# A change to a kernel

A Trainium2 kernel in Tile. Each change is traced through the code before it is run; then its result is given, and at the end why.

## The reference

~~~python
import numpy as np
import jax
import jax.numpy as jnp
def _softmax(x, axis=-1):
    return jax.nn.softmax(x, axis=axis)
def _gelu(x):
    return jax.nn.gelu(x, approximate=True)
def _silu(x):
    return jax.nn.silu(x)
def _sigmoid(x):
    return jax.nn.sigmoid(x)
def _layernorm(x, axis=-1, eps=1e-05):
    m = jnp.mean(x, axis=axis, keepdims=True)
    v = jnp.var(x, axis=axis, keepdims=True)
    return (x - m) / jnp.sqrt(v + eps)
def _scatter_add(tgt, idx, src, axis=0):
    return tgt.at[idx].add(src)
def _segment_sum(src, seg, n):
    return jax.ops.segment_sum(src, seg, n)
kernel_name = 'mk_adaln_d1_jaxref_r8_f3fc06'
def setup_inputs(seed: int=0):
    np.random.seed(seed)
    _w = jnp.asarray
    def _L0_attn_setup():
        import jax, jax.numpy as jnp
        import numpy as np
        D = 128
        M = 16
        H = D // M
        EPS = 1e-05
        def _rmsnorm(x, w, eps=EPS):
            var = jnp.mean(jnp.square(x), axis=-1, keepdims=True)
            return x * jax.lax.rsqrt(var + eps) * w
        key = jax.random.key(seed)
        ks = jax.random.split(key, 5)
        B, T = (4, 128)
        x = jax.random.normal(ks[0], (B, T, D), dtype=jnp.float32)
        norm_w = jnp.ones((D,), dtype=jnp.float32)
        s = 1.0 / np.sqrt(D)
        W_v = jax.random.uniform(ks[1], (D, D), dtype=jnp.float32, minval=-s, maxval=s)
        W_a = jax.random.uniform(ks[2], (H * M * (M + 1), D), dtype=jnp.float32, minval=-s, maxval=s)
        W_out = jax.random.uniform(ks[3], (D, D), dtype=jnp.float32, minval=-s, maxval=s)
        return {'x': x, 'norm_w': norm_w, 'W_v': W_v, 'W_a': W_a, 'W_out': W_out}
    _L0_attn_in = _L0_attn_setup()
    def _L0_ffn_setup():
        import jax, jax.numpy as jnp
        import numpy as np
        SWIGLU_ALPHA = 1.702
        SWIGLU_LIMIT = 7.0
        TOP_K = 4
        key = jax.random.key(seed)
        k = jax.random.split(key, 5)
        B, S, D, E, I = (2, 128, 128, 8, 256)
        return {'hidden_states': jax.random.normal(k[0], (B, S, D), dtype=jnp.float32), 'router_weight': jax.random.normal(k[1], (E, D), dtype=jnp.float32) * 0.02, 'router_bias': jnp.zeros((E,), dtype=jnp.float32), 'gate_up_proj': jax.random.normal(k[2], (E, 2 * I, D), dtype=jnp.float32) * 0.02, 'gate_up_proj_bias': jnp.zeros((E, 2 * I), dtype=jnp.float32), 'down_proj': jax.random.normal(k[3], (E, D, I), dtype=jnp.float32) * 0.02, 'down_proj_bias': jnp.zeros((E, D), dtype=jnp.float32)}
    _L0_ffn_in = _L0_ffn_setup()
    _L0_c = _w((lambda *s: np.random.randn(*s).astype(np.float32) * 0.05)(8, 128))
    _L0_wmod = _w((lambda *s: np.random.randn(*s).astype(np.float32) * 0.05)(128, 6 * 128) * 128 ** (-0.5))
    _d = {'L0_attn_x': _L0_attn_in['x'], 'L0_attn_norm_w': _L0_attn_in['norm_w'], 'L0_attn_W_v': _L0_attn_in['W_v'], 'L0_attn_W_a': _L0_attn_in['W_a'], 'L0_attn_W_out': _L0_attn_in['W_out'], 'L0_ffn_router_weight': _L0_ffn_in['router_weight'], 'L0_ffn_router_bias': _L0_ffn_in['router_bias'], 'L0_ffn_gate_up_proj': _L0_ffn_in['gate_up_proj'], 'L0_ffn_gate_up_proj_bias': _L0_ffn_in['gate_up_proj_bias'], 'L0_ffn_down_proj': _L0_ffn_in['down_proj'], 'L0_ffn_down_proj_bias': _L0_ffn_in['down_proj_bias'], 'L0_c': _L0_c, 'L0_wmod': _L0_wmod}
    _x0 = _d['L0_attn_x']
    _d['L0_attn_x'] = jax.random.normal(jax.random.fold_in(jax.random.key(seed), 1), (8, 512, 128), dtype=_x0.dtype)
    del _x0
    return _d
def reference(L0_attn_x, L0_attn_norm_w, L0_attn_W_v, L0_attn_W_a, L0_attn_W_out, L0_ffn_router_weight, L0_ffn_router_bias, L0_ffn_gate_up_proj, L0_ffn_gate_up_proj_bias, L0_ffn_down_proj, L0_ffn_down_proj_bias, L0_c, L0_wmod):
    def _L0_attn_ref(x, norm_w, W_v, W_a, W_out):
        import jax, jax.numpy as jnp
        import numpy as np
        D = 128
        M = 16
        H = D // M
        EPS = 1e-05
        def _rmsnorm(x, w, eps=EPS):
            var = jnp.mean(jnp.square(x), axis=-1, keepdims=True)
            return x * jax.lax.rsqrt(var + eps) * w
        B, T, _ = x.shape
        h = _rmsnorm(x, norm_w)
        v = (h @ W_v.T).reshape(B, T, H, M)
        gate_logits = (h @ W_a.T).reshape(B, T, H, M, M + 1)
        gates = jax.nn.softmax(gate_logits, axis=-1)
        a0 = gates[..., 0]
        A = gates[..., 1:]
        A_t = jnp.moveaxis(A, 1, 0)
        u_t = jnp.moveaxis(a0 * v, 1, 0)
        def step(state, inp):
            At, ut = inp
            new = jnp.einsum('bhij,bhj->bhi', At, state) + ut
            return (new, new)
        init = jnp.zeros((B, H, M), dtype=x.dtype)
        _, ys = jax.lax.scan(step, init, (A_t, u_t))
        h_out = jnp.moveaxis(ys, 0, 1).reshape(B, T, D)
        return x + h_out @ W_out.T
    def _L0_ffn_ref(hidden_states, router_weight, router_bias, gate_up_proj, gate_up_proj_bias, down_proj, down_proj_bias):
        import jax, jax.numpy as jnp
        import numpy as np
        SWIGLU_ALPHA = 1.702
        SWIGLU_LIMIT = 7.0
        TOP_K = 4
        B, S, D = hidden_states.shape
        E = router_weight.shape[0]
        x = hidden_states.reshape(-1, D)
        N = x.shape[0]
        logits = x @ router_weight.T + router_bias
        topk_logits, topk_idx = jax.lax.top_k(logits, TOP_K)
        topk_w = jax.nn.softmax(topk_logits.astype(jnp.float32), axis=-1)
        combine = jnp.zeros((N, E), dtype=jnp.float32)
        combine = combine.at[jnp.arange(N)[:, None], topk_idx].set(topk_w)
        gate_up = jnp.einsum('nd,ejd->nej', x, gate_up_proj) + gate_up_proj_bias
        gate, up = jnp.split(gate_up, 2, axis=-1)
        gate = jnp.minimum(gate, SWIGLU_LIMIT)
        up = jnp.clip(up, -SWIGLU_LIMIT, SWIGLU_LIMIT)
        act = (up + 1.0) * gate * jax.nn.sigmoid(SWIGLU_ALPHA * gate)
        out = jnp.einsum('nei,edi->ned', act, down_proj) + down_proj_bias
        y = jnp.einsum('ned,ne->nd', out, combine.astype(out.dtype))
        return y.reshape(B, S, D)
    x = L0_attn_x
    mod = (_silu(L0_c) @ L0_wmod).reshape(L0_c.shape[0], 6, 1, -1)
    sa, ca, ga, sb, cb, gb = (mod[:, 0], mod[:, 1], mod[:, 2], mod[:, 3], mod[:, 4], mod[:, 5])
    ga = (2 * (ga >= 0) - 1) * jnp.maximum(jnp.abs(ga), 0.25)
    gb = (2 * (gb >= 0) - 1) * jnp.maximum(jnp.abs(gb), 0.25)
    h = _layernorm(x, axis=-1) * (1 + ca) + sa
    x = x + ga * _L0_attn_ref(h, L0_attn_norm_w, L0_attn_W_v, L0_attn_W_a, L0_attn_W_out)
    h = _layernorm(x, axis=-1) * (1 + cb) + sb
    x = x + gb * _L0_ffn_ref(h, L0_ffn_router_weight, L0_ffn_router_bias, L0_ffn_gate_up_proj, L0_ffn_gate_up_proj_bias, L0_ffn_down_proj, L0_ffn_down_proj_bias)
    return x
_drawn_inputs = setup_inputs
def setup_inputs(seed=0):
    import zlib
    import numpy as np
    out = dict(_drawn_inputs(seed))
    spreads = {'L0_attn_norm_w': (1.0, 0.6),
     'L0_ffn_router_bias': (0.0, 0.8),
     'L0_ffn_gate_up_proj_bias': (0.0, 0.8),
     'L0_ffn_down_proj_bias': (0.0, 0.69)}
    factors = {'L0_attn_W_v': 7.575,
     'L0_attn_W_a': 8.0,
     'L0_attn_W_out': 7.306,
     'L0_ffn_router_weight': 6.153,
     'L0_ffn_gate_up_proj': 8.0,
     'L0_ffn_down_proj': 8.0}
    for name, (base, spread) in spreads.items():
        noise = np.random.default_rng([zlib.crc32(name.encode()), seed]).standard_normal(out[name].shape)
        drawn = base * np.exp(spread * noise) if base else spread * noise
        out[name] = jnp.asarray(drawn.astype(out[name].dtype))
    for name, factor in factors.items():
        out[name] = (out[name] * factor).astype(out[name].dtype)
    return out
~~~

## The kernel

This version passes the check below.

~~~python
import math
from contextlib import ExitStack
import concourse.bass as bass
import concourse.tile as tile
from concourse import mybir
from concourse.masks import make_identity
from concourse._compat import with_exitstack
F32 = mybir.dt.float32
AF = mybir.ActivationFunctionType
ALU = mybir.AluOpType
AX = mybir.AxisListType
P = 128
EPS = 1e-5
ALPHA = 1.702
LIMIT = 7.0
TOP_K = 4
SILU_MAX = ALPHA * LIMIT / (1.0 + math.exp(-ALPHA * LIMIT))
@with_exitstack
def adaln_block_kernel(
    ctx: ExitStack,
    tc: tile.TileContext,
    x: bass.AP,
    norm_w: bass.AP,
    wa_t: bass.AP,
    wv_t: bass.AP,
    wo_t: bass.AP,
    rw_t: bass.AP,
    r_bias: bass.AP,
    gu_t: bass.AP,
    gu_bias: bass.AP,
    dn_t: bass.AP,
    dn_bias: bass.AP,
    c_in: bass.AP,
    w_mod: bass.AP,
    out: bass.AP,
):
    nc = tc.nc
    B, T, D = x.shape
    H, M = 8, 16
    J = M + 1
    E = rw_t.shape[1]
    I = dn_t.shape[1]
    IC = I // P
    TQ = P // B
    NCH = T // (2 * TQ)
    CW = 2 * P
    NP = NCH * TQ
    NS = NCH // 2
    NW = 2 * CW
    GP = 2
    GW = GP * B
    NG = TQ // GP
    const = ctx.enter_context(tc.tile_pool(name="const", bufs=1))
    xs_p = ctx.enter_context(tc.tile_pool(name="xs", bufs=9))
    tok = ctx.enter_context(tc.tile_pool(name="tok", bufs=2))
    lg_p = ctx.enter_context(tc.tile_pool(name="lg", bufs=3))
    et_p = ctx.enter_context(tc.tile_pool(name="et", bufs=2))
    scan_p = ctx.enter_context(tc.tile_pool(name="scan", bufs=2))
    ffn_p = ctx.enter_context(tc.tile_pool(name="ffn", bufs=2))
    small = ctx.enter_context(tc.tile_pool(name="small", bufs=2))
    dram = ctx.enter_context(tc.tile_pool(name="dram", bufs=2, space=bass.MemoryType.DRAM))
    PS = bass.MemoryType.PSUM
    ps_s = ctx.enter_context(tc.tile_pool(name="ps_s", bufs=2, space=PS))
    ps_mm = ctx.enter_context(tc.tile_pool(name="ps_mm", bufs=2, space=PS))
    ps_gt = ctx.enter_context(tc.tile_pool(name="ps_gt", bufs=2, space=PS))
    ps_dn = ctx.enter_context(tc.tile_pool(name="ps_dn", bufs=1, space=PS))
    ps_misc = ctx.enter_context(tc.tile_pool(name="ps_misc", bufs=1, space=PS))
    def misc_psum(name):
        return ps_misc.tile([P, 512], F32, tag="misc", name=name)
    c_sb = const.tile([B, D], F32, name="c_sb")
    nc.sync.dma_start(c_sb, c_in)
    wmod_sb = ffn_p.tile([P, 6 * D], F32, tag="wB", name="wmod_sb", bufs=1)
    nc.scalar.dma_start(wmod_sb, w_mod)
    xs = {}
    def load_x(c):
        xs[c] = xs_p.tile([P, 2, D], F32, tag="x", name=f"x{c}")
        src = x.rearrange("b (c q k) d -> c k q b d", q=TQ, k=2)
        for k in range(2):
            nc.sync.dma_start(xs[c][:, k, :], src[c, k])
    load_x(0)
    load_x(1)
    nw_sb = const.tile([P, 1], F32, name="nw_sb")
    nc.sync.dma_start(nw_sb, norm_w)
    wav = const.tile([P, (J + 1) * P], F32, name="wav")
    wa_raw = lg_p.tile([P, P, J], F32, tag="L", name="wa_raw")
    nc.scalar.dma_start(wa_raw[:, : P // 2, :], wa_t[:, : P // 2 * J])
    nc.scalar.dma_start(wa_raw[:, P // 2 :, :], wa_t[:, P // 2 * J :])
    nc.scalar.dma_start(wav[:, J * P :], wv_t)
    load_x(2)
    wo_sb = const.tile([P, D], F32, name="wo_sb")
    nc.sync.dma_start(wo_sb, wo_t)
    rw_sb = const.tile([P, E], F32, name="rw_sb")
    nc.scalar.dma_start(rw_sb, rw_t)
    rb_sb = const.tile([P, E], F32, name="rb_sb")
    nc.scalar.dma_start(rb_sb, r_bias.to_broadcast([P, E]))
    gub_sb = const.tile([P, E, 2 * IC], F32, name="gub_sb")
    nc.scalar.dma_start(gub_sb, gu_bias.rearrange("p (e j) -> p e j", e=E))
    dnb_sb = const.tile([E, D], F32, name="dnb_sb")
    nc.scalar.dma_start(dnb_sb, dn_bias)
    gu_sb = const.tile([P, E, 2 * I], F32, name="gu_sb")
    nc.scalar.dma_start(gu_sb, gu_t.rearrange("p (e j) -> p e j", e=E))
    dn_sb = const.tile([P, E * IC, D], F32, name="dn_sb")
    nc.scalar.dma_start(dn_sb, dn_t.rearrange("e (ic p) d -> p (e ic) d", p=P))
    ident = const.tile([P, P], F32, name="ident")
    make_identity(nc, ident)
    same = const.tile([P, P], F32, name="same")
    nc.gpsimd.memset(same, 1.0)
    same3 = same.rearrange("p (h k) -> p h k", k=M)
    nc.gpsimd.affine_select(
        out=same3, in_=same3, compare_op=ALU.is_ge, fill=0.0, base=0,
        pattern=[[-M, H], [0, M]], channel_multiplier=1,
    )
    nc.gpsimd.affine_select(
        out=same3, in_=same3, compare_op=ALU.is_ge, fill=0.0, base=M - 1,
        pattern=[[M, H], [0, M]], channel_multiplier=-1,
    )
    head = const.tile([H, P], F32, name="head")
    nc.gpsimd.memset(head, 1.0)
    head3 = head.rearrange("p (h k) -> p h k", k=M)
    nc.gpsimd.affine_select(
        out=head3, in_=head3, compare_op=ALU.is_equal, fill=0.0, base=0,
        pattern=[[-1, H], [0, M]], channel_multiplier=1,
    )
    state0 = const.tile([P, B], F32, name="state0")
    nc.gpsimd.memset(state0, 0.0)
    mhalf = const.tile([P, 2], F32, name="mhalf")
    nc.gpsimd.memset(mhalf, -0.5)
    lower = const.tile([P, E, E], F32, name="lower")
    nc.gpsimd.memset(lower, 1.0)
    nc.gpsimd.affine_select(
        out=lower, in_=lower, compare_op=ALU.is_gt, fill=0.0, base=0,
        pattern=[[1, E], [-1, E]], channel_multiplier=0,
    )
    mod = const.tile([P, 6, D], F32, name="mod")
    def modulation():
        sil = small.tile([B, D], F32, tag="sil", name="sil", bufs=1)
        nc.scalar.activation(sil, c_sb, AF.Silu)
        psil = misc_psum("psil")
        nc.tensor.transpose(psil[:, :B], sil, ident[:B, :B])
        silT = tok.tile([P, TQ, B], F32, tag="hn", name="silT")
        nc.vector.tensor_copy(silT, psil[:, :B].unsqueeze(1).to_broadcast([P, TQ, B]))
        for half in range(2):
            pmod = misc_psum(f"pmod{half}")
            nc.tensor.matmul(
                pmod[:, : 3 * D],
                silT.rearrange("p t b -> p (t b)"),
                wmod_sb[:, half * 3 * D : (half + 1) * 3 * D],
                start=True, stop=True,
            )
            m3 = mod[:, 3 * half : 3 * half + 3, :]
            nc.scalar.copy(m3.rearrange("p a d -> p (a d)"), pmod[:, : 3 * D])
            nc.vector.tensor_scalar(m3[:, 1, :], m3[:, 1, :], 1.0, None, ALU.add)
            sgn = tok.tile([P, D], F32, tag="sgn", name=f"sgn{half}", bufs=1)
            nc.vector.tensor_scalar(sgn, m3[:, 2, :], 0.0, 2.0, ALU.is_ge, ALU.mult)
            mag = tok.tile([P, D], F32, tag="mag", name=f"mag{half}", bufs=1)
            nc.vector.scalar_tensor_tensor(mag, m3[:, 2, :], -1.0, m3[:, 2, :], ALU.mult, ALU.max)
            nc.vector.tensor_scalar(mag, mag, 0.25, None, ALU.max)
            nc.vector.scalar_tensor_tensor(m3[:, 2, :], sgn, -1.0, mag, ALU.add, ALU.mult)
    def gate_weights(i):
        cols = slice(i * P // 2, (i + 1) * P // 2)
        nc.vector.tensor_copy(
            wav[:, : J * P].rearrange("p (j c) -> p j c", c=P)[:, :, cols],
            wa_raw[:, cols, :].rearrange("p c j -> p j c"),
        )
    ub1_sb = const.tile([P, E, IC], F32, name="ub1_sb")
    gb_sb = const.tile([P, E, IC], F32, name="gb_sb")
    def biases():
        nc.vector.tensor_scalar(ub1_sb, gub_sb[:, :, IC:], 1.0, None, ALU.add)
        nc.vector.tensor_scalar(gb_sb, gub_sb[:, :, :IC], ALPHA, None, ALU.mult)
    def mod_row(i):
        return mod[:, i, :].unsqueeze(1).to_broadcast([P, 2, D])
    todo = {}
    def at(slot, fn, *args, o=5):
        todo.setdefault((slot, o), []).append((fn, args))
    def ln_stats(d, src, tag):
        d["mv"] = small.tile([P, 2, 2], F32, tag="mv" + tag, name="mv" + tag)
        for k in range(2):
            st = small.tile([P, 6], F32, tag="st" + tag, name="st" + tag)
            nc.vector.bn_stats(st, src[:, k, :])
            nc.vector.bn_aggr(d["mv"][:, k, :], st)
        rs = small.tile([P, 2], F32, tag="rs" + tag, name="rs" + tag)
        nc.gpsimd.tensor_scalar(rs, d["mv"][:, :, 1], EPS, None, ALU.add)
        nc.gpsimd.tensor_tensor(rs, rs, mhalf, ALU.pow)
        d["rs"] = rs
    def ln_apply(d, dst, src, tag):
        nm = small.tile([P, 2], F32, tag="nm" + tag, name="nm" + tag)
        nc.vector.scalar_tensor_tensor(
            nm, d["mv"][:, :, 0], -1.0, d["rs"], ALU.mult, ALU.mult
        )
        for k in range(2):
            nc.scalar.activation(
                dst[:, k, :], src[:, k, :], AF.Identity,
                bias=nm[:, k : k + 1], scale=d["rs"][:, k : k + 1],
            )
    def ln_mod(dst, scale_i, shift_i):
        nc.gpsimd.tensor_tensor(dst, dst, mod_row(scale_i), ALU.mult)
        nc.gpsimd.tensor_tensor(dst, dst, mod_row(shift_i), ALU.add)
    G = {}
    def g_ln(c):
        G[c] = g = {}
        ln_stats(g, xs[c], "a")
    def g_h(c):
        g = G[c]
        g["h"] = tok.tile([P, 2, D], F32, tag="h", name=f"h{c}")
        ln_apply(g, g["h"], xs[c], "a")
    def g_mod(c):
        ln_mod(G[c]["h"], 1, 0)
    def g_sq(c):
        g = G[c]
        ms = small.tile([P, 2], F32, tag="ms", name=f"ms{c}")
        for k in range(2):
            sq = tok.tile([P, D], F32, tag="sq", name=f"sq{c}_{k}", bufs=1)
            nc.scalar.activation(sq, g["h"][:, k, :], AF.Square, accum_out=ms[:, k : k + 1])
        rr = small.tile([P, 2], F32, tag="rr", name=f"rr{c}")
        nc.gpsimd.tensor_scalar(rr, ms, 1.0 / D, EPS, ALU.mult, ALU.add)
        nc.gpsimd.tensor_tensor(rr, rr, mhalf, ALU.pow)
        g["rr"] = rr
    def g_hn(c):
        g = G[c]
        g["hn"] = tok.tile([P, 2, D], F32, tag="hn", name=f"hn{c}")
        for k in range(2):
            nc.scalar.activation(
                g["hn"][:, k, :], g["h"][:, k, :], AF.Copy, scale=g["rr"][:, k : k + 1]
            )
    def g_tr(c):
        g = G[c]
        ph = misc_psum(f"ph{c}")
        for k in range(2):
            nc.tensor.transpose(ph[:, k * P : (k + 1) * P], g["hn"][:, k, :], ident)
        g["hnT"] = tok.tile([P, CW], F32, tag="hnT", name=f"hnT{c}")
        nc.scalar.activation(g["hnT"], ph[:, :CW], AF.Copy, scale=nw_sb)
    def g_xg(c):
        g = G[c]
        nc.gpsimd.tensor_tensor(g["h"], g["h"], mod_row(2), ALU.mult)
        nc.gpsimd.tensor_tensor(xs[c], xs[c], g["h"], ALU.add)
    def g_mm(c, b):
        g = G[c]
        if b == 0:
            g["L"] = lg_p.tile([P, J + 1, CW], F32, tag="L", name=f"L{c}")
        pg = ps_mm.tile([P, 2, CW], F32, tag="mm", name=f"pg{c}_{b}")
        for jj in range(2):
            j = 2 * b + jj
            nc.tensor.matmul(
                pg[:, jj, :], wav[:, j * P : (j + 1) * P], g["hnT"], start=True, stop=True
            )
        nc.scalar.copy(g["L"][:, 2 * b : 2 * b + 2, :], pg)
    def half(p, i=None, n=1):
        w = P // n
        return slice(p * P + (i or 0) * w, p * P + ((i or 0) + 1) * w if i is not None else (p + 1) * P)
    def g_max(c, p, i):
        g = G[c]
        if p == 0 and i == 0:
            g["mx"] = tok.tile([P, CW], F32, tag="mx", name=f"mx{c}")
        cols = half(p, i, 2)
        nc.vector.tensor_reduce(
            g["mx"][:, cols], g["L"][:, :J, cols].rearrange("p j t -> p t j"), AX.X, ALU.max
        )
    JP = [(0, 9), (9, J)]
    def g_sub(c, p, i):
        g = G[c]
        j0, j1 = JP[i]
        e = g["L"][:, j0:j1, half(p)]
        nc.gpsimd.tensor_tensor(
            e, e, g["mx"][:, half(p)].unsqueeze(1).to_broadcast([P, j1 - j0, P]), ALU.subtract
        )
    def g_exp(c, p):
        e = G[c]["L"][:, :J, half(p)]
        nc.scalar.activation(e, e, AF.Exp)
    def g_sum(c, p, i):
        g = G[c]
        if p == 0 and i == 0:
            g["z"] = tok.tile([P, CW], F32, tag="z", name=f"z{c}")
        cols = half(p, i, 2)
        nc.vector.tensor_reduce(
            g["z"][:, cols], g["L"][:, :J, cols].rearrange("p j t -> p t j"), AX.X, ALU.add
        )
    def g_rec(c, p):
        z = G[c]["z"][:, half(p)]
        nc.vector.reciprocal(z, z)
    def g_norm(c, p, i):
        g = G[c]
        j0, j1 = JP[i]
        e = g["L"][:, j0:j1, half(p)]
        nc.gpsimd.tensor_tensor(
            e, e, g["z"][:, half(p)].unsqueeze(1).to_broadcast([P, j1 - j0, P]), ALU.mult
        )
        if i == 0:
            u = g["L"][:, 0, half(p)]
            nc.gpsimd.tensor_tensor(u, u, g["L"][:, J, half(p)], ALU.mult)
    def g_et(c, i0, n):
        g = G[c]
        if i0 == 0:
            g["U"] = et_p.tile([H, M, P], F32, tag="U", name=f"U{c}")
            nc.sync.dma_start(g["U"], g["L"][:, 0, half(0)])
            g["ET"] = et_p.tile([P, M, P], F32, tag="ET", name=f"ET{c}")
        for i in range(i0, i0 + n):
            nc.sync.dma_start(g["ET"][:, i, :], g["L"][i :: M, 1:J, half(0)])
    S = {}
    SV = {}
    state = {"s": state0}
    PR = {}
    def s_u(gr):
        c, r = divmod(gr, NG)
        S[gr] = ps_s.tile([P, (M + 1) * GW], F32, tag="S", name=f"S{gr}")
        nc.tensor.matmul(
            S[gr][:, : M * GW].rearrange("p (i w) -> p i w", w=GW),
            head, G[c]["U"][:, :, r * GW : (r + 1) * GW], start=True, stop=False,
            skip_group_check=True,
        )
    def s_even(n):
        c, q = divmod(n, TQ)
        pr = scan_p.tile([P, M, B], F32, tag="pr", name=f"pr{n}", bufs=3)
        nc.vector.tensor_tensor(
            pr, G[c]["ET"][:, :, q * B : (q + 1) * B],
            state["s"].unsqueeze(1).to_broadcast([P, M, B]), ALU.mult,
        )
        sl = n % GP
        nc.tensor.matmul(
            S[n // GP][:, : M * GW].rearrange("p (i w) -> p i w", w=GW)[:, :, sl * B : (sl + 1) * B],
            same, pr, start=False, stop=True, skip_group_check=True,
        )
    def s_odd(n):
        c, q = divmod(n, TQ)
        sl = n % GP
        bank = S[n // GP]
        sm = bank[:, : M * GW].rearrange("p (i w) -> p i w", w=GW)[:, :, sl * B : (sl + 1) * B]
        ed = G[c]["L"][:, :J, P + q * B : P + (q + 1) * B]
        nc.vector.tensor_tensor(ed[:, 1:, :], ed[:, 1:, :], sm, ALU.mult)
        s2 = bank[:, M * GW + sl * B : M * GW + (sl + 1) * B]
        nc.vector.tensor_reduce(s2, ed.rearrange("p j b -> p b j"), AX.X, ALU.add)
        state["s"] = s2
    HG = NG // 2
    def s_out(gr):
        hc, r = divmod(gr, HG)
        if r == 0:
            SV[hc] = scan_p.tile([P, M + 1, HG * GW], F32, tag="SV", name=f"SV{hc}")
        nc.scalar.copy(
            SV[hc][:, :, r * GW : (r + 1) * GW],
            S.pop(gr).rearrange("p (i w) -> p i w", w=GW),
        )
    A = {}
    def a_y(c, hf):
        if hf == 0:
            A[c] = {
                "yP": scan_p.tile([P, P], F32, tag="yP", name=f"yP{c}"),
                "yD": scan_p.tile([P, P], F32, tag="yD", name=f"yD{c}"),
            }
        sv = SV.pop(2 * c + hf)
        cols = slice(hf * P // 2, (hf + 1) * P // 2)
        nc.sync.dma_start(A[c]["yP"][:, cols], sv[::M, :M, :])
        nc.gpsimd.tensor_copy(A[c]["yD"][:, cols], sv[:, M, :])
    def a_mm(c):
        a = A[c]
        a["po"] = misc_psum(f"po{c}")
        for k, y in enumerate((a["yP"], a["yD"])):
            nc.tensor.matmul(
                a["po"][:, k * P : (k + 1) * P], y, wo_sb,
                start=True, stop=True,
            )
    def a_x1(c):
        a = A[c]
        t = tok.tile([P, 2, D], F32, tag="t", name=f"t{c}", bufs=1)
        nc.vector.tensor_tensor(
            t, a["po"][:, :CW].rearrange("p (k d) -> p k d", d=D), mod_row(2), ALU.mult
        )
        nc.gpsimd.tensor_tensor(xs[c], xs[c], t, ALU.add)
    def a_ln(c):
        ln_stats(A[c], xs[c], "b")
    def a_h(c):
        A[c]["h"] = tok.tile([P, 2, D], F32, tag="h2", name=f"h2_{c}", bufs=1)
        ln_apply(A[c], A[c]["h"], xs[c], "b")
    def a_mod(c):
        ln_mod(A[c]["h"], 4, 3)
    F = {}
    def a_tr(c):
        s, r = divmod(c, 2)
        ph = misc_psum(f"ph2_{c}")
        for k in range(2):
            nc.tensor.transpose(ph[:, k * P : (k + 1) * P], A[c]["h"][:, k, :], ident)
        if r == 0:
            F[s] = {"h2T": ffn_p.tile([P, NW], F32, tag="h2T", name=f"h2T{s}")}
        nc.scalar.copy(F[s]["h2T"][:, r * CW : (r + 1) * CW], ph[:, :CW])
    KT = NW // P
    def r_lg(s):
        f = F[s]
        pr = misc_psum(f"pr{s}")
        for k in range(KT):
            nc.tensor.matmul(
                pr[:, k * E : (k + 1) * E], f["h2T"][:, k * P : (k + 1) * P], rw_sb,
                start=True, stop=True,
            )
        f["lg"] = lg = small.tile([P, KT, E], F32, tag="lg", name=f"lg{s}")
        nc.vector.tensor_tensor(
            lg, pr[:, : KT * E].rearrange("p (k e) -> p k e", e=E),
            rb_sb.unsqueeze(1).to_broadcast([P, KT, E]), ALU.add,
        )
        lmx = small.tile([P, KT], F32, tag="lmx", name=f"lmx{s}")
        nc.vector.tensor_reduce(lmx, lg, AX.X, ALU.max)
        f["le"] = le = small.tile([P, KT, E], F32, tag="le", name=f"le{s}")
        nc.vector.tensor_tensor(
            le, lg, lmx.unsqueeze(2).to_broadcast([P, KT, E]), ALU.subtract
        )
    def r_exp(s):
        le = F[s]["le"]
        nc.scalar.activation(le, le, AF.Exp)
    def r_rank(s):
        f = F[s]
        other = f["lg"].unsqueeze(2).to_broadcast([P, KT, E, E])
        mine = f["lg"].unsqueeze(3).to_broadcast([P, KT, E, E])
        gt = small.tile([P, KT, E, E], F32, tag="gt", name=f"gt{s}", bufs=1)
        nc.vector.tensor_tensor(gt, other, mine, ALU.is_gt)
        eq = small.tile([P, KT, E, E], F32, tag="eq", name=f"eq{s}", bufs=1)
        nc.vector.tensor_tensor(eq, other, mine, ALU.is_equal)
        eqf = eq.rearrange("p k e f -> p k (e f)")
        nc.gpsimd.tensor_tensor(
            eqf, eqf,
            lower.rearrange("p e f -> p (e f)").unsqueeze(1).to_broadcast([P, KT, E * E]),
            ALU.mult,
        )
        nc.gpsimd.tensor_tensor(gt, gt, eq, ALU.add)
        f["gt"] = gt
    def r_comb(s):
        f = F[s]
        rank = small.tile([P, KT, E], F32, tag="rank", name=f"rank{s}")
        nc.vector.tensor_reduce(rank, f["gt"], AX.X, ALU.add)
        comb = small.tile([P, KT, E], F32, tag="comb", name=f"comb{s}")
        nc.vector.scalar_tensor_tensor(comb, rank, float(TOP_K), f["le"], ALU.is_lt, ALU.mult)
        cs = small.tile([P, KT], F32, tag="cs", name=f"cs{s}")
        nc.vector.tensor_reduce(cs, comb, AX.X, ALU.add)
        nc.vector.reciprocal(cs, cs)
        nc.vector.tensor_tensor(
            comb, comb, cs.unsqueeze(2).to_broadcast([P, KT, E]), ALU.mult
        )
        f["comb"] = comb
    def r_bc(s):
        f = F[s]
        pc = misc_psum(f"pc{s}")
        for k in range(KT):
            nc.tensor.transpose(pc[:E, k * P : (k + 1) * P], f["comb"][:, k, :], ident)
        f["cT"] = small.tile([E, NW], F32, tag="cT", name=f"cT{s}")
        nc.scalar.copy(f["cT"], pc[:E, :])
        cA = ffn_p.tile([P, NW], F32, tag="w", name=f"cA{s}")
        nc.scalar.mul(cA[:E, :], pc[:E, :], 1.0 / ALPHA)
        f["cD"] = dram.tile([E, NW], F32, tag="cD", name=f"cD{s}")
        nc.sync.dma_start(f["cD"], cA[:E, :])
    def r_wb(s, e0, n):
        f = F[s]
        if e0 == 0:
            f["wB"] = ffn_p.tile([P, E, NW], F32, tag="wB", name=f"wB{s}", bufs=1)
        src = f["cD"][e0 : e0 + n].rearrange("e n -> (e n)").unsqueeze(0)
        nc.sync.dma_start(f["wB"][:, e0 : e0 + n, :], src.to_broadcast([P, n * NW]))
    def e_front(s, u):
        e, ic = divmod(u, IC)
        f = F[s]
        pup = ps_mm.tile([P, NW], F32, tag="mm", name=f"pup{s}_{u}")
        nc.tensor.matmul(
            pup, gu_sb[:, e, I + ic * P : I + (ic + 1) * P], f["h2T"], start=True, stop=True
        )
        up = ffn_p.tile([P, NW], F32, tag="up", name=f"up{s}_{u}", bufs=5)
        nc.scalar.activation(up, pup, AF.Identity, bias=ub1_sb[:, e, ic : ic + 1])
        nc.gpsimd.tensor_scalar(up, up, 1.0 + LIMIT, 1.0 - LIMIT, ALU.min, ALU.max)
        f["up", u] = up
    def e_gate(s, u):
        e, ic = divmod(u, IC)
        f = F[s]
        pgt = ps_gt.tile([P, NW], F32, tag="gt", name=f"pgt{s}_{u}")
        nc.tensor.matmul(
            pgt, gu_sb[:, e, ic * P : (ic + 1) * P], f["h2T"], start=True, stop=True
        )
        nc.scalar.activation(pgt, pgt, AF.Silu, bias=gb_sb[:, e, ic : ic + 1], scale=ALPHA)
        f["gt", u] = pgt
    def e_act(s, u):
        f = F[s]
        up = f["up", u]
        nc.vector.scalar_tensor_tensor(up, f.pop(("gt", u)), SILU_MAX, up, ALU.min, ALU.mult)
    def e_down(s, e):
        f = F[s]
        pd = ps_dn.tile([P, NW], F32, tag="pd", name=f"pd{s}_{e}")
        for ic in range(IC):
            nc.tensor.matmul(
                pd, dn_sb[:, e * IC + ic, :], f.pop(("up", e * IC + ic)),
                start=(ic == 0), stop=(ic == IC - 1),
            )
        f["pd", e] = pd
    def e_comb(s, e):
        f = F[s]
        pd = f.pop(("pd", e))
        if e == 0:
            f["yT"] = ffn_p.tile([P, NW], F32, tag="yT", name=f"yT{s}")
            nc.vector.tensor_tensor(f["yT"], pd, f["wB"][:, e, :], ALU.mult)
            return
        w = ffn_p.tile([P, NW], F32, tag="w", name=f"w{s}_{e}")
        nc.vector.tensor_tensor(w, pd, f["wB"][:, e, :], ALU.mult)
        nc.gpsimd.tensor_tensor(f["yT"], f["yT"], w, ALU.add)
    def e_out(s, r):
        f = F[s]
        c = 2 * s + r
        pb = misc_psum(f"pb{c}")
        for k in range(2):
            blk = slice((2 * r + k) * P, (2 * r + k + 1) * P)
            o = pb[:, k * P : (k + 1) * P]
            nc.tensor.matmul(o, f["yT"][:, blk], ident, start=True, stop=False)
            nc.tensor.matmul(o, f["cT"][:, blk], dnb_sb, start=False, stop=True)
        t = tok.tile([P, 2, D], F32, tag="y", name=f"y{c}", bufs=1)
        nc.vector.tensor_tensor(
            t, pb[:, :CW].rearrange("p (k d) -> p k d", d=D), mod_row(5), ALU.mult
        )
        nc.gpsimd.tensor_tensor(t, t, xs[c], ALU.add)
        dst = out.rearrange("b (c q k) d -> c k q b d", q=TQ, k=2)
        for k in range(2):
            nc.sync.dma_start(dst[c, k], t[:, k, :])
    for n in range(-1, NP):
        if n >= 0:
            at(n, s_odd, n, o=0)
        if n + 1 < NP:
            at(n, s_even, n + 1, o=1)
    for gr in range(NP // GP):
        at(gr * GP - 2, s_u, gr, o=0 if gr == 0 else 2)
        at(gr * GP + GP, s_out, gr, o=2)
    at(-60, modulation)
    at(-39, gate_weights, 0)
    at(-39, gate_weights, 1)
    at(-30, biases)
    for c in range(NCH):
        s0 = c * TQ
        if c >= 3:
            at(s0 - 48, load_x, c)
        at(s0 - 44, g_ln, c)
        at(s0 - 43, g_h, c)
        at(s0 - 42, g_mod, c)
        at(s0 - 41, g_sq, c)
        at(s0 - 40, g_hn, c)
        at(s0 - 39, g_tr, c)
        at(s0 - 38, g_xg, c)
        for b in range((J + 1) // 2):
            at(s0 - 32 + b * 12 // 9, g_mm, c, b)
        for p in range(2):
            for i in range(2):
                at(s0 - 20 + 2 * p + i, g_max, c, p, i)
                at(s0 - 18 + 2 * p + i, g_sub, c, p, i)
                at(s0 - 14 + 3 * p + i, g_sum, c, p, i)
                at(s0 - 11 + 3 * p + i, g_norm, c, p, i)
            at(s0 - 15, g_exp, c, p)
            at(s0 - 12 + 3 * p, g_rec, c, p)
        for r in range(4):
            at(s0 - 9 + r, g_et, c, 4 * r, 4)
        e0 = s0 + TQ
        at(s0 + TQ // 2 + 1, a_y, c, 0, o=3)
        at(e0 + 1, a_y, c, 1, o=3)
        at(e0 + 3, a_mm, c)
        at(e0 + 3, a_x1, c)
        at(e0 + 4, a_ln, c)
        at(e0 + 5, a_h, c)
        at(e0 + 5, a_mod, c)
        at(e0 + 6, a_tr, c)
    for s in range(NS):
        e0 = (2 * s + 2) * TQ
        at(e0 + 7, r_lg, s)
        at(e0 + 8, r_exp, s)
        at(e0 + 8, r_rank, s)
        at(e0 + 9, r_comb, s)
        at(e0 + 10, r_bc, s)
        for k in range(4):
            at(e0 + 11 + k, r_wb, s, 2 * k, 2)
        for u in range(E * IC):
            at(e0 + 7 + 2 * u, e_front, s, u)
            at(e0 + 8 + 2 * u, e_gate, s, u)
            at(e0 + 9 + 2 * u, e_act, s, u)
        for e in range(E):
            at(e0 + 12 + 4 * e, e_down, s, e)
            at(e0 + 14 + 4 * e, e_comb, s, e)
        at(e0 + 44, e_out, s, 0)
        at(e0 + 45, e_out, s, 1)
    with tc.manual_schedule():
        for key in sorted(todo):
            for fn, args in todo[key]:
                fn(*args)
def kernel(**inputs):
    import numpy as np
    import concourse.bacc as bacc
    from concourse.bass_utils import run_bass_kernel_spmd
    a = {n: np.asarray(v) for n, v in inputs.items()}
    E, I2, D = a["L0_ffn_gate_up_proj"].shape
    laid = {
        "x": a["L0_attn_x"],
        "norm_w": a["L0_attn_norm_w"].reshape(D, 1),
        "wa_t": a["L0_attn_W_a"].T,
        "wv_t": a["L0_attn_W_v"].T,
        "wo_t": a["L0_attn_W_out"].T,
        "rw_t": a["L0_ffn_router_weight"].T,
        "r_bias": a["L0_ffn_router_bias"].reshape(1, E),
        "gu_t": a["L0_ffn_gate_up_proj"].transpose(2, 0, 1).reshape(D, E * I2),
        "gu_bias": a["L0_ffn_gate_up_proj_bias"].reshape(E * I2 // 128, 128).T,
        "dn_t": a["L0_ffn_down_proj"].transpose(0, 2, 1),
        "dn_bias": a["L0_ffn_down_proj_bias"],
        "c": a["L0_c"],
        "w_mod": a["L0_wmod"],
    }
    nc = bacc.Bacc("TRN2", target_bir_lowering=False, num_devices=1)
    arrays, args = {}, []
    for name, v in laid.items():
        v = np.ascontiguousarray(v)
        arrays[f"in_{name}_dram"] = v
        args.append(
            nc.dram_tensor(f"in_{name}_dram", v.shape, mybir.dt.from_np(v.dtype), kind="ExternalInput").ap()
        )
    args.append(
        nc.dram_tensor("out_0_dram", laid["x"].shape, F32, kind="ExternalOutput").ap()
    )
    with tile.TileContext(nc) as tc:
        adaln_block_kernel(tc, *args)
    r = run_bass_kernel_spmd(nc, [arrays], core_ids=[0])
    return r.results[0]["out_0_dram"]
~~~

## The check

Each version is built for the chip and then run in the instruction-level simulator with its race detector on. The run must end, and the outputs must be finite and agree with the reference within bounds. A version can fail by a data race, a semaphore race, a deadlock, NaN or inf, wrong values, a read of memory that it has not written, or a refusal by the build. The simulator fills memory that was never written with NaN and refuses most reads of bytes that still belong to an earlier tile. Tile gives a tile its slot at its first write; tiles of one tag take their slots in the order in which the code first writes them, while other ready work may be reordered; a deadlock over slots is found when the kernel is built.

## Change 1, to the kernel above

~~~diff
--- before.py
+++ after.py
@@ -314,10 +314,12 @@
             pr, G[c]["ET"][:, :, q * B : (q + 1) * B],
             state["s"].unsqueeze(1).to_broadcast([P, M, B]), ALU.mult,
         )
+        PR[n] = pr
+    def s_sum(n):
         sl = n % GP
         nc.tensor.matmul(
             S[n // GP][:, : M * GW].rearrange("p (i w) -> p i w", w=GW)[:, :, sl * B : (sl + 1) * B],
-            same, pr, start=False, stop=True, skip_group_check=True,
+            same, PR.pop(n), start=False, stop=True, skip_group_check=True,
         )
     def s_odd(n):
         c, q = divmod(n, TQ)
@@ -514,6 +516,7 @@
             at(n, s_odd, n, o=0)
         if n + 1 < NP:
             at(n, s_even, n + 1, o=1)
+            at(n, s_sum, n + 1, o=9)
     for gr in range(NP // GP):
         at(gr * GP - 2, s_u, gr, o=0 if gr == 0 else 2)
         at(gr * GP + GP, s_out, gr, o=2)
@@ -536,14 +539,14 @@
             at(s0 - 32 + b * 12 // 9, g_mm, c, b)
         for p in range(2):
             for i in range(2):
-                at(s0 - 20 + 2 * p + i, g_max, c, p, i)
-                at(s0 - 18 + 2 * p + i, g_sub, c, p, i)
-                at(s0 - 14 + 3 * p + i, g_sum, c, p, i)
-                at(s0 - 11 + 3 * p + i, g_norm, c, p, i)
-            at(s0 - 15, g_exp, c, p)
-            at(s0 - 12 + 3 * p, g_rec, c, p)
+                at(s0 - 20 + 4 * p + 2 * i, g_max, c, p, i)
+                at(s0 - 17 + 4 * p + i, g_sub, c, p, i)
+                at(s0 - 11 + 4 * p + 2 * i, g_sum, c, p, i)
+                at(s0 - 8 + 4 * p + i, g_norm, c, p, i)
+            at(s0 - 12, g_exp, c, p)
+            at(s0 - 8 + 4 * p, g_rec, c, p)
         for r in range(4):
-            at(s0 - 9 + r, g_et, c, 4 * r, 4)
+            at(s0 - 6 + r, g_et, c, 4 * r, 4)
         e0 = s0 + TQ
         at(s0 + TQ // 2 + 1, a_y, c, 0, o=3)
         at(e0 + 1, a_y, c, 1, o=3)
~~~

### Trace

1. The diff, hunk by hunk.
   - Hunk 1 splits `s_even`. The Vector multiply stays and stores `PR[n] = pr`. The new `s_sum` issues the `same` matmul from `PR.pop(n)` into the PSUM tile `S[n // GP]`.
   - Hunk 2 places `s_sum(n + 1)` in slot n at `o=9`.
   - Hunk 3 moves `g_max`, `g_sub`, `g_exp`, `g_sum`, `g_rec` and `g_norm` (tiles `L`, `mx`, `z`), and moves `g_et` (tiles `U`, `ET`) from s0-9 to s0-6.

2. Constants: B=8, T=512, TQ=16, NCH=16, NP=256, GP=2, GW=16, CW=256, J=17. Keys are sorted by (slot, o), and calls under one key run in the order in which `at` appended them.

3. Does `s_sum` find its operands? `PR = {}` already exists beside `state`.
   - First trip: slot -2 runs `s_u(0)`. Slot -1 runs `s_even(0)` at o=1 and `s_sum(0)` at o=9. Slot 0 runs `s_odd(0)` at o=0.
   - Middle trip: slot 100 runs `s_odd(100)`, `s_even(101)`, then `s_sum(101)` into S[50]. `s_odd(101)` follows in slot 101.
   - Last trip: slot 254 runs `s_sum(255)`, and of the scan calls slot 255 has only `s_odd(255)`.
   Every pop has its key, and every `s_odd` is coded after its sum.

4. Can the later matmul meet a bank that was already given away? `s_out(gr)` is in slot 2gr+2, while the last sum of the group, n=2gr+1, is in slot 2gr. In slot 2gr-2, `s_out(gr-2)` was appended before `s_u(gr)`, so one of the two `S` slots is free by then. Each tile holds 17*16*4 = 1088 bytes and takes one bank.

5. Can the accumulate bits be lost? The Trainium skill's PSUM page says that a first matmul clears bits over its own bank only. `s_u(gr)` in slot 2gr-2 clears the bank of S[gr], and the sum at the end of that slot, n=2gr-1, goes to S[gr-1], another bank. Between `s_u(gr)` and its two sums no start=True matmul touches the bank, so both add onto U.

6. Tag `pr` has 3 buffers. One is allocated in slot n at o=1 and last read in slot n at o=9, so at most one is open in code order. No slot cycle arises from it.

7. The new softmax slots, relative to s0:
   - max: p0 at -20, -18; p1 at -16, -14
   - sub: p0 at -17, -16; p1 at -13, -12
   - exp: both at -12
   - sum: p0 at -11, -9; p1 at -7, -5
   - rec: p0 at -8; p1 at -4
   - norm: p0 at -8, -7; p1 at -4, -3
   The last `g_mm` is at -32 + 96//9 = -22, before the first max.

8. Two pairs share a slot. Slot -12 first: the p=0 pass appends `g_exp(0)`. The p=1 pass appends `g_sub(1,1)` inside the inner loop and `g_exp(1)` after it. The order is exp(0), sub(1,1), exp(1), which is right for both halves.

9. Slot -8: does the reciprocal come before the multiply? `at(s0 - 8 + 4 * p + i, g_norm, c, p, i)` stands inside `for i in range(2)`, so `g_norm(c,0,0)` is appended during that loop. `at(s0 - 8 + 4 * p, g_rec, c, p)` stands after the loop and is appended later under the same key (s0-8, 5). So `g_norm(c,0,0)` runs first and `nc.vector.reciprocal(z, z)` runs afterwards. Slot -4 repeats this for p=1. In the old schedule rec was at -12+3p and norm at -11+3p+i, a slot apart.

10. What does the early multiply read? `z` is fully written for the half by the sums at -11 and -9 (p1: -7 and -5), so it holds the sum itself. Entries j=0..8 (`JP[0] = (0, 9)`) become e*z instead of e/z. The reciprocal then overwrites z, and `g_norm(.,.,1)` a slot later handles j=9..16 correctly. Tile's dependency tracking follows code order, so the reciprocal waits for the multiply. This is a wrong dataflow and not a race.

11. How large is the error? Gates a0 and A columns 1..8 are scaled by z squared. After the max subtraction z lies between 1 and 17. The logits have spread about 8/sqrt(3)*1.43, near 6.6, with `norm_w` drawn as exp(0.6 n). With 17 such logits z averages about 1.5 and z squared about 2.5. The mean row sum of A becomes about (8/17)*2.5 plus about 8/17, near 1.6, where the reference keeps it below 1.

12. Does that stay finite? The recurrence multiplies 512 such nonnegative matrices. Growth of 0.17 per step in the logarithm passes fp32's limit (e^88), and 0.085 per step is enough for a square to overflow in the second layernorm's `bn_stats` or in its variance. A mean factor near 1.6, with some loss from fluctuation, suggests 0.3 or more per step. The 64 independent batch and head chains each have a chance to overflow. In plain arithmetic, inf in the state would also meet zero entries of `same` and `head` style products in the matmul, and inf*0 is NaN.

13. Remaining places: `g_et` at -6..-3 reads half 0, last written at -7. `s_u` for the chunk is at -2 and `s_even` at -1, after all four `g_et` calls. ET(c-2) is last read near s0-18, before ET(c) is first written. `mx` lives -20..-12 and `z` lives -11..-3, both under two periods of 16. The p=1 half of `L` is done at -3 and first read by `s_odd` in slot s0.

14. Weighing: the split of `s_even` holds. The certain fault is `g_norm(.,.,0)` ahead of `g_rec` in slots -8 and -4 of every chunk. It makes the scan amplify, so over 512 steps inf or NaN is forecast before the final comparison. Finite but wrong values are the alternative if the growth were weaker than estimated.

Verdict before the run: it produces NaN or inf (chance of passing: 2 in 100).

### Result

The version produced NaN or inf.

~~~text
NonfiniteError: stb_1686 has 76 nonfinite elements, 9.895833333333332%
~~~

## Trying a fix

Step 9 found this fault. The message's `stb_1686` is the `[P, 6]` tile `st` + `b` that `bn_stats` writes in `a_ln`: 76 of 128*6 = 768 elements is 9.8958%, the overflow step 12 forecasts. `g_rec` must precede `g_norm(c, p, 0)` in both slots.

~~~diff
--- before.py
+++ after.py
@@ -545,5 +545,5 @@
                 at(s0 - 8 + 4 * p + i, g_norm, c, p, i)
             at(s0 - 12, g_exp, c, p)
-            at(s0 - 8 + 4 * p, g_rec, c, p)
+            at(s0 - 8 + 4 * p, g_rec, c, p, o=4)
         for r in range(4):
             at(s0 - 6 + r, g_et, c, 4 * r, 4)
~~~

With `o=4` the key of `g_rec` sorts before the `o=5` key of `g_norm(c, p, 0)` in slots s0-8 and s0-4, and the last sums stand earlier, at s0-9 and s0-5. All 17 rows are then scaled by 1/z. No tile or buffer is added. The remaining risk is a hidden fault in the later `s_sum` or `g_et`, but their first writes and last reads check out in code order. Chance of passing: 95 in 100.

The patched version passed the check.

The run confirms that placing `g_rec` at `o=4`, ahead of the `o=5` norms, is enough in the simulator; the patched version was not run on a chip. The patch cures the fault and keeps the whole change, the `s_sum` split and every new slot included. The one-slot gap that the old schedule left between reciprocal and first multiply stays removed, as the change had it. No other place needs mending. No run tested the `s_sum` split alone.

## Why change 1 failed

The order comes from the kernel's last loop: `sorted(todo)` orders the (slot, o) keys, and calls under one key keep their append order. Tile keeps program order between dependent accesses, so it preserves whichever order of `g_rec` and `g_norm` the code gives, and a chip would compute the same wrong gates (not run). Before the change, separate slots protected these lines, so the place of `g_rec` after the inner loop did not matter.

The trace in hindsight. The forecast was right. Steps 9 and 10 decided it and hold. A side clause of step 12 is off: `head` multiplies only `U`, which does not depend on the state, so of the two only `same` has zeros that could meet an infinite state. Steps 11 and 12 rest on an estimated mean of z² and growth rate. The result settles that growth sufficed for nonfinite values. A `bn_stats` tile as the one reported fits step 12's square-overflow branch. Steps 3 to 6 cleared the `s_sum` split, and the patched version keeps it.

To carry over. When stages are rescheduled into a list keyed by slot, compute the slots of each producer and consumer. Where slots coincide, compare `o`, and where `o` is equal too, read the append order of the loops: a call after an inner loop lands behind the calls that the inner loop appended under the same key in that pass.
